# A change to a kernel

A Trainium2 kernel in raw Bass. Each change is traced through the code before it is run; then its result is given, and at the end why.

## The inputs

From the reference program:

~~~python
kernel_name = 'mk_adj_resnorm_d2_adj_r2_01cb90'
~~~

The reference program's inputs, by name, type and shape:

~~~text
x: float32 [128, 128, 128]
adj: float32 [128, 128]
L0_gnn_W1: float32 [256, 128]
L0_gnn_b1: float32 [256]
L0_gnn_g1: float32 [256]
L0_gnn_be1: float32 [256]
L0_gnn_W2: float32 [128, 256]
L0_gnn_b2: float32 [128]
L0_gnn_g2: float32 [128]
L0_gnn_be2: float32 [128]
L1_gnn_Wg0: float32 [128, 128]
L1_gnn_bg0: float32 [128]
L1_gnn_Wg1: float32 [128, 128]
L1_gnn_bg1: float32 [128]
L1_gnn_Wih: float32 [4, 512, 128]
L1_gnn_Whh: float32 [4, 512, 128]
L1_gnn_bih: float32 [4, 512]
L1_gnn_bhh: float32 [4, 512]
~~~

## The kernel

This version passes the check below. Parts that the changes do not touch are left out, as marked.

~~~python
from contextlib import ExitStack
from dataclasses import dataclass
import numpy as np
import concourse.bass as bass
from concourse import mybir
ALU = mybir.AluOpType
ACT = mybir.ActivationFunctionType
AX_X = mybir.AxisListType.X
F32 = mybir.dt.float32
F16 = mybir.dt.float16
P = 128
BANK = 512
CB = BANK // P
GB = 2 * CB
EPS = 1e-5
W_SCALE = 16.0
I, F, G, O = range(4)
T_TILE = 16
@dataclass(frozen=True)
class Unit:
    p: int
    tile: int
    s: int
    @property
    def first(self):
        return self.s == 0
    @property
    def last(self):
        return self.s == self.p - 1
    @property
    def windows(self):
        return min(CB, P // self.p - CB * self.tile)
    @property
    def cols(self):
        return BANK if self.p == 1 else self.windows * P
    @property
    def gates(self):
        return (G, I, O) if self.first else (G, I, F, O)
    def times(self):
        t0 = self.p * CB * self.tile + self.s
        return slice(t0, t0 + self.p * (self.windows - 1) + 1, self.p)
def sources(u):
    if u.p == 3:
        return [Unit(2, min(12 * u.tile + 11, 125) // 8, 1)]
    if u.p == 4:
        return [Unit(2, (16 * u.tile + 15) // 8, 1), Unit(3, min((16 * u.tile + 15) // 12, 10), 2)]
    return []
def late_units():
    at = {}
    for tile in range(16):
        for s in range(2):
            at[Unit(2, tile, s)] = 4.0 * (2 * tile + 2.5 * s)
    for tile in range(11):
        for s in range(3):
            at[Unit(3, tile, s)] = 25.0 + 6.0 * (3 * tile + s)
    for tile in range(8):
        for s in range(4):
            at[Unit(4, tile, s)] = 80.0 + 9.06 * (4 * tile + s) if tile < 4 else 1000.0 + 10 * s + tile
    waiting, order = sorted(at, key=lambda u: (at[u], u.p, u.tile)), []
    while waiting:
        done = set(order)
        for u in waiting:
            needs = sources(u) + ([] if u.first else [Unit(u.p, u.tile, u.s - 1)])
            if all(v in done for v in needs):
                break
        waiting.remove(u)
        order.append(u)
    return order
N_EARLY = 2 * 16
UNITS = [Unit(1, n, 0) for n in range(N_EARLY)] + late_units()
NUMBER = {u: n for n, u in enumerate(UNITS)}
GATE0 = [sum(len(u.gates) for u in UNITS[:n]) for n in range(len(UNITS) + 1)]
PART0 = [sum(not u.first for u in UNITS[:n]) for n in range(len(UNITS) + 1)]
EARLY_RING, LATE_RING = 3, 6
def gate_bank(q):
    return q % EARLY_RING if q < GATE0[N_EARLY] else (q - GATE0[N_EARLY]) % LATE_RING
def ln_slots():
    turns, adds, moments, scalings = {}, {}, {}, {}
    end = len(UNITS) - 1
    def put(table, n, piece):
        table.setdefault(min(n, end), []).append(piece)
    wanted = []
    for tile in range(P // T_TILE):
        ready = max(NUMBER[v] for v in sources(Unit(4, tile, 0))) + 1
        wanted.append((max(ready, NUMBER[Unit(4, tile, 0)]), tile, range(0, 3)))
        wanted.append((NUMBER[Unit(4, tile, 3)] + 1, tile, range(3, 4)))
    free = 0
    for at, tile, rows in sorted(wanted, key=lambda w: w[:2]):
        for r in rows:
            at = free = max(at, free)
            put(turns, at, (tile, r))
            put(adds, at + 1, (tile, r))
            free += 1
        put(moments, at + 1, (tile, rows.start))
        for r in rows:
            put(scalings, at + 3 + (r - rows.start), (tile, r))
    return turns, adds, moments, scalings
TURNS, ADDS, MOMENTS, SCALINGS = ln_slots()
def in_order(table):
    return [piece for n in sorted(table) for piece in table[n]]
TURN_ORDER, ADD_ORDER, MOMENT_ORDER, SCALING_ORDER = (
    in_order(t) for t in (TURNS, ADDS, MOMENTS, SCALINGS))
assert TURN_ORDER == ADD_ORDER
def moment_rows(piece):
    return range(0, 3) if piece[1] == 0 else range(3, 4)
def moment_of(tile, r):
    return MOMENT_ORDER.index((tile, 0 if r < 3 else 3))
def resnorm_gnn_kernel(nc, x, adj, W1, b1, g1, be1, W2, b2, g2, be2,
                       Wg0, bg0, Wg1, bg1, Wih, Whh, bih, bhh, out):
    B = x.shape[0]
    H1 = W1.shape[0] // P
    CHUNKS = B // CB
    GROUPS = B // GB
    GCOLS = GB * P
    PERIODS = Wih.shape[0]
    NG = 4 * PERIODS
    TILES = P // T_TILE
    assert x.shape[1:] == (P, P) and H1 == 2 and B == P and GROUPS == 16 and PERIODS == 4
    x_rows = x.rearrange("b n d -> n b d")
    x1_dram = nc.dram_tensor("x1_scratch", [B, P, P], F32, kind="Internal").ap()
    x1_rows = x1_dram.rearrange("b n d -> n b d")
    with ExitStack() as ctx:
        def sb(name, shape, dt=F32):
            return ctx.enter_context(nc.sbuf_tensor(name, shape, dt))
        def sem(name):
            return ctx.enter_context(nc.semaphore(name))
# ... lines 127 to 129 left out
        minus_half = sb("minus_half", [P, 16])
# ... lines 131 to 155 left out
        hist = store[:, 1, :].bitcast(F16).rearrange("p (s t b) -> p s t b", s=2, b=B)
        slots = store[:, 0, :].rearrange("p (k n) -> p k n", n=GCOLS)
# ... lines 158 to 161 left out
        res = [ring[:, k, :].rearrange("p (b n) -> p b n", b=GB) for k in range(4)]
# ... lines 163 to 166 left out
        def z_slot(g):
            return slots[:, g, :].rearrange("p (b n) -> p b n", b=GB)
        def gnn16(g):
            return slots[:, g, :].bitcast(F16).rearrange("p (s h n) -> p s h n", s=2, h=2)
        CELLS = {2: 3, 3: 3, 4: 4}
        cell_bufs, hid_bufs = {}, {}
        for n, (p, k) in enumerate((p, k) for p, count in CELLS.items() for k in range(count)):
            cell_bufs[p, k] = slots[:, n // 2, n % 2 * BANK:(n % 2 + 1) * BANK]
# ... lines 175 to 186 left out
        N_CONSTS = 8
        W_JOBS = (2 * NG - 4) // 4
        ln_stats = sb("ln_stats", [P, GB, 6])
        ln_mv = sb("ln_mv", [P, 2, 5, GB])
        end_stats = sb("end_stats", [P, 2, 4, CB, 6])
        end_mv = sb("end_mv", [P, 4, 5, 4 * CB])
        ps = ctx.enter_context(nc.psum_tensor("ps", [P, 8, BANK], F32))
        U0, Z, H0, U1, GNN = (3, 4), (5, 6), (7, 3), (4, 5), (6, 7)
        TURN = 6
# ... lines 196 to 209 left out
        z_ready, z_turned, y_ready, y_stats, ln_var, ln_step, ln_rstd, x1_ready = (
            sem(n) for n in ("z_ready", "z_turned", "y_ready", "y_stats", "ln_var", "ln_step", "ln_rstd",
                             "x1_ready"))
# ... lines 213 to 215 left out
        gnn_summed, gnn_hi_done, gnn_lo_done = sem("gnn_summed"), sem("gnn_hi_done"), sem("gnn_lo_done")
        gate_summed, gate_done, cell_part, cell_done, tanh_done, hid_done, hi_done, lo_done = (
            sem(n) for n in ("gate_summed", "gate_done", "cell_part", "cell_done", "tanh_done", "hid_done",
                             "hi_done", "lo_done"))
# ... lines 220 to 224 left out
        def split_weights(job):
            if job < PERIODS:
                return wih[:, :, job * BANK:(job + 1) * BANK]
            return whh[:, :, (job - PERIODS) * BANK:(job - PERIODS + 1) * BANK]
        def wait(eng, semaphore, count):
            if not isinstance(count, int) or count > 0:
                eng.wait_ge(semaphore, count)
        def chunks_by_four(eng, body):
            for c in range(4):
                body(c, c)
            with eng.Fori(1, CHUNKS // 4) as k:
                for q in range(4):
                    body(k * 4 + q, q)
        def columns(buffer, u):
            if u.p == 1:
                return buffer[:, 0:BANK].rearrange("k (t b) -> k t b", b=CB)
            return buffer[:, 0:u.cols].rearrange("k (w b) -> k w b", b=B)
        def unit_input(u, part):
            if u.p == 1:
                return gnn16(u.tile // 2)[:, part, u.tile % 2, :].rearrange("k (t b) -> k t b", b=CB)
            return hist[:, part, u.times(), :]
        def unit_output(u, part):
            if u.p == 1:
                return hist[:, part, :, u.tile * CB:(u.tile + 1) * CB]
            if u.last:
                return hist[:, part, u.times(), :]
            return columns(hid_bufs[u.p, u.tile % CELLS[u.p]][:, part, :], u)
        def unit_cell(n):
            u = UNITS[n]
            if u.p == 1:
                return acts[:, n % 2, G, :]
            return cell_bufs[u.p, u.tile % CELLS[u.p]][:, 0:u.cols]
        block = ctx.enter_context(nc.Block())
        @block.sync
        def _(sp):
            sp.dma_start(adj_n[:], adj).then_inc(ld_adj, 16)
            def load_x(c, slot):
                wait(sp, agg_summed, c - 3)
                sp.dma_start(x_in[:, slot, :].rearrange("p (b d) -> p b d", b=CB),
                             x_rows[:, bass.ds(c * CB, CB), :]).then_inc(x_loaded[slot], 16)
# ... lines 265 to 275 left out
            for k, v in enumerate((bg0, bg1)):
                sp.dma_start(bg_rows[:, k, :], v.rearrange("(a n) -> a n", a=1).broadcast_to([P, P]))\
                    .then_inc(ld_bg, 16)
            sp.dma_start(wg0_sb[:], Wg0).then_inc(ld_wg, 16)
            sp.dma_start(wg1_sb[:], Wg1).then_inc(ld_wg, 16)
            sp.dma_start(lstm_rows[:, 0:NG, :], Wih.rearrange("a (g p) d -> p (a g) d", p=P)).then_inc(ld_lstm, 16)
            sp.dma_start(lstm_rows[:, NG:2 * NG - 4, :],
                         Whh[1:PERIODS].rearrange("a (g p) d -> p (a g) d", p=P)).then_inc(ld_lstm, 16)
# ... lines 284 to 286 left out
            def load_residual(g):
                sp.dma_start(res[g % 4], x_rows[:, g * GB:(g + 1) * GB, :]).then_inc(res_loaded[g % 4], 16)
            def spill(g):
                sp.wait_ge(x1_ready, g + 1)
                sp.dma_start(x1_rows[:, g * GB:(g + 1) * GB, :], res[g % 4]).then_inc(x1_spilled[g % 4], 16)
            sp.wait_ge(chan_summed, H1 * CHUNKS)
            for g in range(4):
                load_residual(g)
            for g in range(GROUPS):
                spill(g)
                if 2 <= g < GROUPS - 2:
                    sp.wait_ge(x1_spilled[(g - 2) % 4], 16 * ((g - 2) // 4 + 1))
                    sp.wait_ge(u0_summed, 2 * (g - 1))
                    load_residual(g + 2)
            def load_x1(tile):
                sp.dma_start(x1_tile[tile % X1_RING], x1_dram[:, tile * T_TILE:(tile + 1) * T_TILE, :])\
                    .then_inc(x1_loaded[tile % X1_RING], 16)
# ... lines 304 to 325 left out
        def _(pool):
# ... lines 327 to 333 left out
            for m in (ident, ident16):
                nc.gpsimd.affine_select(out=m[:], in_=m[:], compare_op=ALU.not_equal, fill=1.0, base=0,
                                        pattern=[[-1, P]], channel_multiplier=1).then_inc(consts_done, 1)
            pool.wait_ge(prep_dve, DEG_STEP)
            nc.gpsimd.tensor_tensor(small[:, 4:5], small[:, 3:4], minus_half[:, 0:1], ALU.pow)\
                .then_inc(dinv_done, 1)
            for n, cols in enumerate((slice(0, H1), slice(H1, H1 + 1))):
                pool.wait_ge(bn_moments, H1 if n == 0 else H1 + 1)
                width = cols.stop - cols.start
                nc.gpsimd.tensor_scalar(bn_rstd[:, cols], mean_var[:, cols, 1], EPS, 1.0, ALU.add, ALU.mult)\
                    .then_inc(bn_rstd_done, 1)
                pool.wait_ge(bn_rstd_done, 2 * n + 1)
                nc.gpsimd.tensor_tensor(bn_rstd[:, cols], bn_rstd[:, cols], minus_half[:, 0:width], ALU.pow)\
                    .then_inc(bn_rstd_done, 1)
            for g in range(GROUPS):
                pool.wait_ge(ln_var, g + 1)
                nc.gpsimd.tensor_tensor(ln_mv[:, g % 2, 4, :], ln_mv[:, g % 2, 3, :], minus_half[:, 0:GB], ALU.pow)\
                    .then_inc(ln_rstd, 1)
            for n, piece in enumerate(MOMENT_ORDER):
                rows = moment_rows(piece)
                cols = slice(rows.start * CB, rows.stop * CB)
                pool.wait_ge(end_var, n + 1)
                nc.gpsimd.tensor_tensor(end_mv[:, piece[0] % 4, 4, cols], end_mv[:, piece[0] % 4, 3, cols],
                                        minus_half[:, 0:CB * len(rows)], ALU.pow).then_inc(end_rstd, 1)
        @block.tensor
        def _(pe):
# ... lines 360 to 363 left out
            for j in range(4):
                last = nc.tensor.transpose(ps[:, 3, j * P:(j + 1) * P], w12_rows[:, j, :], ident[:])
            last.then_inc(prep_pe, 1)
            pe.wait_ge(prep_dve, ADJT_STEP)
            nc.tensor.matmul(ps[:, 2, 0:P], ones[:], adjT[:], start=True, stop=True).then_inc(prep_pe, 1)
# ... lines 369 to 373 left out
            def aggregate(k, j):
                c, q = 4 * k + j, j % 4
                pe.wait_ge(x_loaded[q], 16 * (k + j // 4 + 1))
                wait(pe, agg_copied, c - 1)
                for b in range(CB):
                    last = nc.tensor.matmul(ps[:, q % 2, b * P:(b + 1) * P], x_in[:, q, b * P:(b + 1) * P],
                                            ahatT[:], start=True, stop=True)
                last.then_inc(agg_summed, 1)
            def channels(c, q):
                pe.wait_ge(agg_copied, c + 1)
                wait(pe, chan_stored, H1 * (c - 1))
                for h in range(H1):
                    nc.tensor.matmul(ps[:, 2 + 2 * (q % 2) + h, :], w1T[:, h, :], aggT[:, q % 2, :],
                                     start=True, stop=True).then_inc(chan_summed, 1)
# ... lines 388 to 400 left out
            for job in range(W_JOBS):
                wait(pe, w_lo_done, job - 1)
                for j in range(4):
                    last = nc.tensor.transpose(ps[:, 6 + job % 2, j * P:(j + 1) * P],
                                               lstm_rows[:, job * 4 + j, :], ident[:])
                last.then_inc(w_turned, 1)
            def second_layer(c, q):
                pe.wait_ge(relu_done, H1 * (c + 1))
                wait(pe, out_stored, c - 1)
                for h in range(H1):
                    last = nc.tensor.matmul(ps[:, q % 2, :], w2T[:, h, :], relu1[:, q % 2, h, :],
                                            start=(h == 0), stop=(h == H1 - 1))
                last.then_inc(out_summed, 1)
            chunks_by_four(pe, second_layer)
            def lstm_unit(n):
                u = UNITS[n]
                for v in sources(u):
                    pe.wait_ge(lo_done, NUMBER[v] + 1)
                if u.p == 1:
                    pe.wait_ge(gnn_lo_done, u.tile + 1)
                if u.p == 2 and u.first:
                    pe.wait_ge(lo_done, N_EARLY)
                late_ring = n >= N_EARLY
                for j, gate in enumerate(u.gates):
                    q = GATE0[n] + j
                    freed = q - (LATE_RING if q >= GATE0[N_EARLY] + LATE_RING else EARLY_RING) + 1
                    wait(pe, gate_done, freed)
                    acc = columns(ps[:, gate_bank(q), :], u)
                    col = (4 * (u.p - 1) + gate) * P
                    w_hi, w_lo = wih[:, 0, col:col + P], wih[:, 1, col:col + P]
                    x_hi, x_lo = unit_input(u, 0), unit_input(u, 1)
                    nc.tensor.matmul(acc, w_hi, x_hi, start=True, stop=False)
                    nc.tensor.matmul(acc, w_hi, x_lo, start=False, stop=False)
                    last = nc.tensor.matmul(acc, w_lo, x_hi, start=False, stop=u.first)
                    if not u.first:
                        before = Unit(u.p, u.tile, u.s - 1)
                        col -= 4 * P
                        w_hi, w_lo = whh[:, 0, col:col + P], whh[:, 1, col:col + P]
                        h_hi, h_lo = unit_output(before, 0), unit_output(before, 1)
                        if j == 0:
                            pe.wait_ge(hi_done, NUMBER[before] + 1)
                        nc.tensor.matmul(acc, w_hi, h_hi, start=False, stop=False)
                        nc.tensor.matmul(acc, w_lo, h_hi, start=False, stop=False)
                        if j == 0:
                            pe.wait_ge(lo_done, NUMBER[before] + 1)
                        last = nc.tensor.matmul(acc, w_hi, h_lo, start=False, stop=True)
                    last.then_inc(gate_summed, 1)
            def turn_z(g):
                pe.wait_ge(z_ready, g + 1)
                for h in range(2):
                    wait(pe, y_ready, 2 * (g - 1) + h + 1)
                    if h == 0:
                        wait(pe, u1_copied, 2 * (g - 2))
                    else:
                        wait(pe, gnn_lo_done, 2 * (g - 3) + 1)
                    for b in range(CB):
                        last = nc.tensor.transpose(ps[:, Z[h], b * P:(b + 1) * P], z_slot(g)[:, h * CB + b, :],
                                                   ident[:])
                    last.then_inc(z_turned, 1)
            def mix_u0(g):
                pe.wait_ge(x1_ready, g + 1)
                for h in range(2):
                    wait(pe, h0_copied if h == 0 else u1_copied, 2 * g if h == 0 else 2 * g - 1)
                    for b in range(CB):
                        last = nc.tensor.matmul(ps[:, U0[h], b * P:(b + 1) * P], res[g % 4][:, h * CB + b, :],
                                                adjT[:], start=True, stop=True)
                    last.then_inc(u0_summed, 1)
            def layer_h0(g):
                for h in range(2):
                    pe.wait_ge(u0_copied, 2 * g + h + 1)
                    if h == 0:
                        wait(pe, gnn_lo_done, 2 * g)
                    nc.tensor.matmul(ps[:, H0[h], :], bias_l[:, 0, :], bias_bt[:].rearrange("p b n -> p (b n)"),
                                     start=True, stop=False)
                    nc.tensor.matmul(ps[:, H0[h], :], wg0_sb[:], z_slot(g)[:, h * CB:(h + 1) * CB, :].rearrange(
                        "p b n -> p (b n)"), start=False, stop=True).then_inc(h0_summed, 1)
            def layer_u1(g):
                for h in range(2):
                    pe.wait_ge(h0_copied, 2 * g + h + 1)
                    if h == 1:
                        wait(pe, y_ready, 2 * min(g + 2, GROUPS - 1) + 1)
                    for b in range(CB):
                        last = nc.tensor.matmul(ps[:, U1[h], b * P:(b + 1) * P], h0T[:, h * CB + b, :],
                                                wg1_sb[:], start=True, stop=True)
                    last.then_inc(u1_summed, 1)
            def mix_gnn(g):
                for h in range(2):
                    pe.wait_ge(u1_copied, 2 * g + h + 1)
                    if h == 0:
                        wait(pe, y_ready, 2 * min(g + 2, GROUPS - 1) + 2)
                    nc.tensor.matmul(ps[:, GNN[h], :], bias_l[:, 1, :], bias_tb[:].rearrange("p n b -> p (n b)"),
                                     start=True, stop=False)
                    by_time = ps[:, GNN[h], :].rearrange("p (n b) -> p n b", b=CB)
                    for b in range(CB):
                        last = nc.tensor.matmul(by_time[:, :, b], u1[:, h * CB + b, :], adjT[:],
                                                start=False, stop=(b == CB - 1))
                    last.then_inc(gnn_summed, 1)
            def turn_h(tile, r):
# ... lines 499 to 501 left out
                else:
                    for v in sources(Unit(4, tile, 0)):
                        pe.wait_ge(lo_done, NUMBER[v] + 1)
                wait(pe, end_added, n - 1)
                for m in range(CB):
                    t = tile * T_TILE + 4 * m + r
                    acc = ps[:, TURN + n % 2, m * P:(m + 1) * P]
                    nc.tensor.matmul(acc, hist[:, 0, t, :], ident16[:], start=True, stop=False)
                    last = nc.tensor.matmul(acc, hist[:, 1, t, :], ident16[:], start=False, stop=True)
                last.then_inc(h_turned, 1)
            pe.wait_ge(w_lo_done, W_JOBS)
            pe.wait_ge(out_stored, CHUNKS)
            turn_z(0)
            turn_z(1)
            for g in range(GROUPS):
                if g >= 1:
                    lstm_unit(2 * g - 2)
                mix_u0(g)
                if g + 2 < GROUPS:
                    turn_z(g + 2)
                layer_h0(g)
                if g >= 1:
                    lstm_unit(2 * g - 1)
                layer_u1(g)
                mix_gnn(g)
            lstm_unit(N_EARLY - 2)
            lstm_unit(N_EARLY - 1)
            pe.wait_ge(u1_copied, 2 * GROUPS)
            pe.wait_ge(gnn_lo_done, 2 * GROUPS)
            for n in range(N_EARLY, len(UNITS)):
                lstm_unit(n)
                for tile, r in TURNS.get(n, ()):
                    turn_h(tile, r)
        @block.scalar
        def _(act):
            act.wait_ge(prep_dve, PREP_STEPS)
            def copy_agg(c, q):
                act.wait_ge(agg_summed, c + 1)
                wait(act, chan_summed, H1 * (c - 1))
                nc.scalar.activation(aggT[:, q % 2, :], ps[:, q % 2, :], ACT.Copy).then_inc(agg_copied, 1)
            def store_channels(c, q):
                for h in range(H1):
                    act.wait_ge(chan_summed, H1 * c + h + 1)
                    nc.scalar.activation(store[:, h, bass.ds(c * BANK, BANK)], ps[:, 2 + 2 * (q % 2) + h, :],
                                         ACT.Identity, bias=vec[:, VB1 + h:VB1 + h + 1])\
                        .then_inc(chan_stored, 1)
# ... lines 548 to 564 left out
            def relu_chunk(c, q):
                wait(act, out_summed, c - 1)
                for h in range(H1):
                    nc.scalar.activation(relu1[:, q % 2, h, :], store[:, h, bass.ds(c * BANK, BANK)], ACT.Relu,
                                         bias=bn_shift[:, h:h + 1], scale=bn_scale[:, h:h + 1])\
                        .then_inc(relu_done, 1)
            chunks_by_four(act, relu_chunk)
            act.wait_ge(bn_ready, 2)
            def gates(n):
                u = UNITS[n]
                for j, gate in enumerate(u.gates):
                    q = GATE0[n] + j
                    act.wait_ge(gate_summed, q + 1)
                    if j == 0:
                        wait(act, lo_done, n - 1)
                    row = 4 * (u.p - 1) + gate
                    nc.scalar.activation(acts[:, n % 2, gate, 0:u.cols], ps[:, gate_bank(q), 0:u.cols],
                                         ACT.Tanh if gate == G else ACT.Sigmoid,
                                         bias=gate_bias[:, row:row + 1], scale=1.0 / W_SCALE)\
                        .then_inc(gate_done, 1)
            def tanh_cell(n):
                act.wait_ge(cell_done, n + 1)
                nc.scalar.activation(tanh_c[:, n % 2, 0:UNITS[n].cols], unit_cell(n), ACT.Tanh)\
                    .then_inc(tanh_done, 1)
            def affine_z(g):
                z = slots[:, g, :]
                nc.scalar.activation(z, z, ACT.Identity, bias=bn_shift[:, H1:H1 + 1],
                                     scale=bn_scale[:, H1:H1 + 1]).then_inc(z_ready, 1)
            def copy_u0(g, h):
                act.wait_ge(u0_summed, 2 * g + h + 1)
                nc.scalar.activation(slots[:, g, h * BANK:(h + 1) * BANK], ps[:, U0[h], :], ACT.Copy)\
                    .then_inc(u0_copied, 1)
            def relu_h0(g, h):
                act.wait_ge(h0_summed, 2 * g + h + 1)
                nc.scalar.activation(h0T[:, h * CB:(h + 1) * CB, :].rearrange("p b n -> p (b n)"), ps[:, H0[h], :],
                                     ACT.Relu).then_inc(h0_copied, 1)
            def copy_u1(g, h):
                act.wait_ge(u1_summed, 2 * g + h + 1)
                nc.scalar.activation(u1[:, h * CB:(h + 1) * CB, :].rearrange("p b n -> p (b n)"), ps[:, U1[h], :],
                                     ACT.Copy).then_inc(u1_copied, 1)
            def gnn_hi(g, h):
                act.wait_ge(gnn_summed, 2 * g + h + 1)
                nc.scalar.activation(gnn16(g)[:, 0, h, :], ps[:, GNN[h], :], ACT.Relu).then_inc(gnn_hi_done, 1)
            for g in range(3):
                affine_z(g)
            for g in range(GROUPS):
                if g >= 1:
                    gates(2 * g - 2)
                copy_u0(g, 0)
                copy_u0(g, 1)
                if g >= 1:
                    tanh_cell(2 * g - 2)
                relu_h0(g, 0)
                relu_h0(g, 1)
                if g + 3 < GROUPS:
                    affine_z(g + 3)
                if g >= 1:
                    gates(2 * g - 1)
                copy_u1(g, 0)
                if g >= 1:
                    tanh_cell(2 * g - 1)
                copy_u1(g, 1)
                gnn_hi(g, 0)
                gnn_hi(g, 1)
            for n in range(N_EARLY - 2, len(UNITS)):
                gates(n)
                tanh_cell(n)
        @block.vector
        def _(dve):
            steps = [0]
            def link(instruction):
                instruction.then_inc(prep_dve, 1)
                steps[0] += 1
                dve.wait_ge(prep_dve, steps[0])
# ... lines 639 to 684 left out
            def channel_stats(c, q):
                for h in range(H1):
                    dve.wait_ge(chan_stored, H1 * c + h + 1)
                    nc.vector.bn_stats(st1[:, h, bass.ds(c, 1), :].rearrange("p c s -> p (c s)"),
                                       store[:, h, bass.ds(c * BANK, BANK)]).then_inc(chan_stats, 1)
            chunks_by_four(dve, channel_stats)
            def batch_norm(first, n, rstd_count, gamma, beta, step0):
                cols = slice(first, first + n)
                dve.wait_ge(bn_rstd_done, rstd_count)
                dve.wait_ge(bn_moments, first + n)
                nc.vector.tensor_tensor(bn_scale[:, cols], vec[:, gamma:gamma + n], bn_rstd[:, cols], ALU.mult)\
                    .then_inc(bn_step, 1)
                dve.wait_ge(bn_step, step0 + 1)
                nc.vector.tensor_tensor(bn_shift[:, cols], mean_var[:, cols, 0], bn_scale[:, cols], ALU.mult)\
                    .then_inc(bn_step, 1)
                dve.wait_ge(bn_step, step0 + 2)
                nc.vector.tensor_tensor(bn_shift[:, cols], vec[:, beta:beta + n], bn_shift[:, cols],
                                        ALU.subtract).then_inc(bn_ready, 1)
# ... lines 703 to 712 left out
            def store_out(c, q):
                dve.wait_ge(out_summed, c + 1)
                nc.vector.tensor_scalar(store[:, 0, bass.ds(c * BANK, BANK)], ps[:, q % 2, :],
                                        vec[:, VB2:VB2 + 1], None, ALU.add).then_inc(out_stored, 1)
                dve.wait_ge(out_stored, c + 1)
                nc.vector.bn_stats(st2[:, bass.ds(c, 1), :].rearrange("p c s -> p (c s)"),
                                   store[:, 0, bass.ds(c * BANK, BANK)]).then_inc(out_stats, 1)
# ... lines 720 to 723 left out
            def cell(n):
                u = UNITS[n]
                i, f, gg = (acts[:, n % 2, gate, 0:u.cols] for gate in (I, F, G))
                dve.wait_ge(gate_done, GATE0[n] + 2)
                if u.first:
                    nc.vector.tensor_tensor(unit_cell(n), i, gg, ALU.mult).then_inc(cell_done, 1)
                    return
                c = unit_cell(n)
                nc.vector.tensor_tensor(gg, i, gg, ALU.mult).then_inc(cell_part, 1)
                dve.wait_ge(gate_done, GATE0[n] + 3)
                nc.vector.tensor_tensor(c, f, c, ALU.mult).then_inc(cell_part, 1)
                dve.wait_ge(cell_part, 2 * PART0[n] + 2)
                nc.vector.tensor_tensor(c, gg, c, ALU.add).then_inc(cell_done, 1)
            def hidden(n):
                u = UNITS[n]
                hid = acts[:, n % 2, O, 0:u.cols]
                hi, lo = unit_output(u, 0), unit_output(u, 1)
                dve.wait_ge(gate_done, GATE0[n + 1])
                dve.wait_ge(tanh_done, n + 1)
                nc.vector.tensor_tensor(hid, hid, tanh_c[:, n % 2, 0:u.cols], ALU.mult).then_inc(hid_done, 1)
                dve.wait_ge(hid_done, n + 1)
                nc.vector.tensor_copy(hi, columns(hid, u)).then_inc(hi_done, 1)
                dve.wait_ge(hi_done, n + 1)
                nc.vector.tensor_tensor(lo, columns(hid, u), hi, ALU.subtract).then_inc(lo_done, 1)
            def residual(g):
                dve.wait_ge(res_loaded[g % 4], 16 * (g // 4 + 1))
                for h in range(2):
                    dve.wait_ge(z_turned, 2 * g + h + 1)
                    y = res[g % 4][:, h * CB:(h + 1) * CB, :].rearrange("p b n -> p (b n)")
                    nc.vector.tensor_tensor(y, ps[:, Z[h], :], y, ALU.add).then_inc(y_ready, 1)
            def moments(stats, mv, steps, steps_before, var_done):
                (even, even_m2), (odd, odd_m2) = ((stats[:, :, k], stats[:, :, k + 1]) for k in (1, 4))
                diff, mean, m2, var = (mv[:, k, :] for k in range(4))
                nc.vector.tensor_tensor(diff, even, odd, ALU.subtract).then_inc(steps, 1)
                nc.vector.scalar_tensor_tensor(m2, even_m2, P * EPS, odd_m2, ALU.add, ALU.add).then_inc(steps, 1)
                dve.wait_ge(steps, steps_before + 1)
                nc.vector.scalar_tensor_tensor(mean, diff, -0.5, even, ALU.mult, ALU.add).then_inc(steps, 1)
                nc.vector.scalar_tensor_tensor(var, diff, 0.25, diff, ALU.mult, ALU.mult).then_inc(steps, 1)
                dve.wait_ge(steps, steps_before + 4)
                nc.vector.scalar_tensor_tensor(var, m2, 1.0 / P, var, ALU.mult, ALU.add).then_inc(var_done, 1)
            def x1_moments(g):
                dve.wait_ge(y_ready, 2 * g + 2)
                for b in range(GB):
                    nc.vector.bn_stats(ln_stats[:, b, :], res[g % 4][:, b, :]).then_inc(y_stats, 1)
                dve.wait_ge(y_stats, GB * (g + 1))
                moments(ln_stats[:, :, :], ln_mv[:, g % 2, :, :], ln_step, 4 * g, ln_var)
            def x1_scale(g):
                dve.wait_ge(ln_step, 4 * (g + 1))
                dve.wait_ge(ln_rstd, g + 1)
                for b in range(GB):
                    row = res[g % 4][:, b, :]
                    last = nc.vector.tensor_scalar(row, row, ln_mv[:, g % 2, 1, b:b + 1], ln_mv[:, g % 2, 4, b:b + 1],
                                                   ALU.subtract, ALU.mult)
                last.then_inc(x1_ready, 1)
            def gnn_lo(g):
                for h in range(2):
                    dve.wait_ge(gnn_hi_done, 2 * g + h + 1)
                    nc.vector.scalar_tensor_tensor(gnn16(g)[:, 1, h, :], ps[:, GNN[h], :], 0.0,
                                                   gnn16(g)[:, 0, h, :], ALU.max, ALU.subtract)\
                        .then_inc(gnn_lo_done, 1)
            def end_add(tile, r):
                n = ADD_ORDER.index((tile, r))
                rows = x1_tile[tile % X1_RING].rearrange("p (m r) d -> p r m d", r=4)[:, r, :, :]
                dve.wait_ge(h_turned, n + 1)
                dve.wait_ge(x1_loaded[tile % X1_RING], 16 * (tile // X1_RING + 1))
                nc.vector.tensor_tensor(rows, ps[:, TURN + n % 2, :].rearrange("p (m d) -> p m d", m=CB), rows,
                                        ALU.add).then_inc(end_added, 1)
                dve.wait_ge(end_added, n + 1)
                for m in range(CB):
                    nc.vector.bn_stats(end_stats[:, tile % 2, r, m, :], rows[:, m, :]).then_inc(end_stats_done, 1)
            def end_moments(piece):
                n = MOMENT_ORDER.index(piece)
                tile, rows = piece[0], moment_rows(piece)
                dve.wait_ge(end_stats_done, CB * (ADD_ORDER.index((tile, rows.stop - 1)) + 1))
                cols = slice(rows.start * CB, rows.stop * CB)
                moments(end_stats[:, tile % 2, :, :, :].rearrange("p r m s -> p (r m) s")[:, cols, :],
                        end_mv[:, tile % 4, :, cols], end_step, 4 * n, end_var)
            def end_scale(tile, r):
                n = moment_of(tile, r)
                dve.wait_ge(end_step, 4 * (n + 1))
                dve.wait_ge(end_rstd, n + 1)
                mean, rstd = end_mv[:, tile % 4, 1, :], end_mv[:, tile % 4, 4, :]
                for m in range(CB):
                    row = x1_tile[tile % X1_RING][:, 4 * m + r, :]
                    k = r * CB + m
                    last = nc.vector.tensor_scalar(row, row, mean[:, k:k + 1], rstd[:, k:k + 1],
                                                   ALU.subtract, ALU.mult)
                last.then_inc(end_scaled, 1)
            for g in range(2):
                residual(g)
                x1_moments(g)
            for g in range(2):
                x1_scale(g)
            for g in range(GROUPS):
                if g >= 1:
                    cell(2 * g - 2)
                if g + 2 < GROUPS:
                    residual(g + 2)
                if g >= 1:
                    hidden(2 * g - 2)
                if g + 2 < GROUPS:
                    x1_moments(g + 2)
                if g >= 1:
                    cell(2 * g - 1)
                if g + 2 < GROUPS:
                    x1_scale(g + 2)
                if g >= 1:
                    hidden(2 * g - 1)
                gnn_lo(g)
            for n in range(N_EARLY - 2, len(UNITS)):
                cell(n)
                if n < len(UNITS) - 1:
                    for tile, r in ADDS.get(n, ()):
# ... lines 837 to 849 left out
ADJT_STEP = 1
DEG_STEP = 9
SCALED_STEP = 10
PREP_STEPS = 38
_INS = ['x', 'adj', 'L0_gnn_W1', 'L0_gnn_b1', 'L0_gnn_g1', 'L0_gnn_be1', 'L0_gnn_W2', 'L0_gnn_b2',
        'L0_gnn_g2', 'L0_gnn_be2', 'L1_gnn_Wg0', 'L1_gnn_bg0', 'L1_gnn_Wg1', 'L1_gnn_bg1',
        'L1_gnn_Wih', 'L1_gnn_Whh', 'L1_gnn_bih', 'L1_gnn_bhh']
_OUTS = [((128, 128, 128), 'float32')]
def kernel(**inputs):
# ... lines 859 to 864 left out
    for name in _INS:
        a = _np.ascontiguousarray(inputs[name])
        arrays[f"in_{name}_dram"] = a
        args.append(nc.dram_tensor(f"in_{name}_dram", a.shape, _mybir.dt.from_np(a.dtype), kind="ExternalInput").ap())
    for i, (shape, dtype) in enumerate(_OUTS):
        dt = _mybir.dt.from_np(_np.dtype(dtype))
        args.append(nc.dram_tensor(f"out_{i}_dram", shape, dt, kind="ExternalOutput").ap())
# ... lines 872 to 876 left out
~~~

## The check

Each version is built for the chip and then run in the instruction-level simulator with its race detector on. The run must end, and the outputs must be finite and agree with the reference within bounds. A version can fail by a data race, a semaphore race, a deadlock, NaN or inf, wrong values, a read of memory that it has not written, or a refusal by the build. The simulator fills memory that was never written with NaN and refuses most reads of bytes that still belong to an earlier tile. The race detector takes semaphore waits and drains, with what follows from them, as order. Queue order serves between TensorE's matmuls and transposes, except in the row-tile case below; on another engine it does not order a compute instruction's write after an earlier compute instruction's read, whatever the distance. It also counts as data races, when nothing orders them, two engines on one PSUM bank and 32-partition quadrant, reads included; two matmuls from different row tiles of one tiling mode into one bank and quadrant; and two Pool instructions in which different Q7 cores both read or both write the same 16 partitions, the cores being counted from each operand's start partition. A wait on an engine's compute instruction covers its earlier compute instructions. Most reads of SBUF or PSUM bytes last written under another tensor's name are refused, padding included.

## Change 1, to the kernel above

~~~diff
--- before.py
+++ after.py
@@ -36,15 +36,21 @@
     @property
     def gates(self):
         return (G, I, O) if self.first else (G, I, F, O)
+    @property
+    def blocked(self):
+        return self.p == 1 and self.tile >= N_GROUPED
     def times(self):
         t0 = self.p * CB * self.tile + self.s
         return slice(t0, t0 + self.p * (self.windows - 1) + 1, self.p)
 def sources(u):
+    if u.p == 2:
+        return [Unit(1, N_GROUPED + (8 * u.tile + 7) // 32, 0)]
     if u.p == 3:
         return [Unit(2, min(12 * u.tile + 11, 125) // 8, 1)]
     if u.p == 4:
         return [Unit(2, (16 * u.tile + 15) // 8, 1), Unit(3, min((16 * u.tile + 15) // 12, 10), 2)]
     return []
+N_EARLY, N_GROUPED = 2 * 16, 28
 def late_units():
     at = {}
     for tile in range(16):
@@ -58,7 +64,7 @@
             at[Unit(4, tile, s)] = 80.0 + 9.06 * (4 * tile + s) if tile < 4 else 1000.0 + 10 * s + tile
     waiting, order = sorted(at, key=lambda u: (at[u], u.p, u.tile)), []
     while waiting:
-        done = set(order)
+        done = set(order) | {Unit(1, n, 0) for n in range(N_EARLY)}
         for u in waiting:
             needs = sources(u) + ([] if u.first else [Unit(u.p, u.tile, u.s - 1)])
             if all(v in done for v in needs):
@@ -66,14 +72,22 @@
         waiting.remove(u)
         order.append(u)
     return order
-N_EARLY = 2 * 16
+FILLS = [()] + [(2 * g, 2 * g + 1) for g in range(13)] + [(26,), (27,)]
 UNITS = [Unit(1, n, 0) for n in range(N_EARLY)] + late_units()
 NUMBER = {u: n for n, u in enumerate(UNITS)}
 GATE0 = [sum(len(u.gates) for u in UNITS[:n]) for n in range(len(UNITS) + 1)]
 PART0 = [sum(not u.first for u in UNITS[:n]) for n in range(len(UNITS) + 1)]
 EARLY_RING, LATE_RING = 3, 6
 def gate_bank(q):
-    return q % EARLY_RING if q < GATE0[N_EARLY] else (q - GATE0[N_EARLY]) % LATE_RING
+    return q % EARLY_RING if q < GATE0[N_GROUPED] else (q - GATE0[N_GROUPED]) % LATE_RING
+def gate_before(q):
+    first = GATE0[N_GROUPED]
+    if q < first + EARLY_RING:
+        return q - EARLY_RING
+    return q - LATE_RING if q >= first + LATE_RING else -1
+LN_PIECES = [(0, 0, 4), (0, 4, 8)] + [(g, 0, 8) for g in range(1, 16)]
+def pieces_through(g):
+    return g + 2
 def ln_slots():
     turns, adds, moments, scalings = {}, {}, {}, {}
     end = len(UNITS) - 1
@@ -168,6 +182,7 @@
             return slots[:, g, :].rearrange("p (b n) -> p b n", b=GB)
         def gnn16(g):
             return slots[:, g, :].bitcast(F16).rearrange("p (s h n) -> p s h n", s=2, h=2)
+        last_gnn16 = slots[:, GROUPS - 2:GROUPS, :].bitcast(F16).rearrange("p g (s h n) -> p g s h n", s=2, h=2)
         CELLS = {2: 3, 3: 3, 4: 4}
         cell_bufs, hid_bufs = {}, {}
         for n, (p, k) in enumerate((p, k) for p, count in CELLS.items() for k in range(count)):
@@ -236,14 +251,26 @@
                 for q in range(4):
                     body(k * 4 + q, q)
         def columns(buffer, u):
+            if u.blocked:
+                return buffer[:, 0:BANK].rearrange("k (q t b) -> k t q b", q=4, b=CB)
             if u.p == 1:
                 return buffer[:, 0:BANK].rearrange("k (t b) -> k t b", b=CB)
             return buffer[:, 0:u.cols].rearrange("k (w b) -> k w b", b=B)
+        def gate_columns(buffer, u):
+            if u.blocked:
+                return buffer[:, 0:BANK].rearrange("k (g h n) -> k g h n", g=2, h=2)
+            return columns(buffer, u)
         def unit_input(u, part):
+            if u.blocked:
+                n0 = (u.tile - N_GROUPED) * P
+                return last_gnn16[:, :, part, :, n0:n0 + P]
             if u.p == 1:
                 return gnn16(u.tile // 2)[:, part, u.tile % 2, :].rearrange("k (t b) -> k t b", b=CB)
             return hist[:, part, u.times(), :]
         def unit_output(u, part):
+            if u.blocked:
+                t0 = 32 * (u.tile - N_GROUPED)
+                return hist[:, part, t0:t0 + 32, B - 4 * CB:B].rearrange("k t (q b) -> k t q b", b=CB)
             if u.p == 1:
                 return hist[:, part, :, u.tile * CB:(u.tile + 1) * CB]
             if u.last:
@@ -287,7 +314,7 @@
             def load_residual(g):
                 sp.dma_start(res[g % 4], x_rows[:, g * GB:(g + 1) * GB, :]).then_inc(res_loaded[g % 4], 16)
             def spill(g):
-                sp.wait_ge(x1_ready, g + 1)
+                sp.wait_ge(x1_ready, pieces_through(g))
                 sp.dma_start(x1_rows[:, g * GB:(g + 1) * GB, :], res[g % 4]).then_inc(x1_spilled[g % 4], 16)
             sp.wait_ge(chan_summed, H1 * CHUNKS)
             for g in range(4):
@@ -345,10 +372,22 @@
                 pool.wait_ge(bn_rstd_done, 2 * n + 1)
                 nc.gpsimd.tensor_tensor(bn_rstd[:, cols], bn_rstd[:, cols], minus_half[:, 0:width], ALU.pow)\
                     .then_inc(bn_rstd_done, 1)
-            for g in range(GROUPS):
-                pool.wait_ge(ln_var, g + 1)
-                nc.gpsimd.tensor_tensor(ln_mv[:, g % 2, 4, :], ln_mv[:, g % 2, 3, :], minus_half[:, 0:GB], ALU.pow)\
+            for n, (g, b0, b1) in enumerate(LN_PIECES):
+                mv = ln_mv[:, g % 2, :, :]
+                pool.wait_ge(ln_var, n + 1)
+                nc.gpsimd.tensor_tensor(mv[:, 4, b0:b1], mv[:, 3, b0:b1], minus_half[:, 0:b1 - b0], ALU.pow)\
                     .then_inc(ln_rstd, 1)
+                if g == 0:
+                    continue
+                pool.wait_ge(ln_step, 4 * (n + 1))
+                pool.wait_ge(ln_rstd, n + 1)
+                if g == 1:
+                    pool.wait_ge(x1_ready, n)
+                for b in range(GB):
+                    row = res[g % 4][:, b, :]
+                    last = nc.gpsimd.tensor_scalar(row, row, mv[:, 1, b:b + 1], mv[:, 4, b:b + 1],
+                                                   ALU.subtract, ALU.mult)
+                last.then_inc(x1_ready, 1)
             for n, piece in enumerate(MOMENT_ORDER):
                 rows = moment_rows(piece)
                 cols = slice(rows.start * CB, rows.stop * CB)
@@ -417,15 +456,11 @@
                 for v in sources(u):
                     pe.wait_ge(lo_done, NUMBER[v] + 1)
                 if u.p == 1:
-                    pe.wait_ge(gnn_lo_done, u.tile + 1)
-                if u.p == 2 and u.first:
-                    pe.wait_ge(lo_done, N_EARLY)
-                late_ring = n >= N_EARLY
+                    pe.wait_ge(gnn_lo_done, 2 * GROUPS if u.blocked else u.tile + 1)
                 for j, gate in enumerate(u.gates):
                     q = GATE0[n] + j
-                    freed = q - (LATE_RING if q >= GATE0[N_EARLY] + LATE_RING else EARLY_RING) + 1
-                    wait(pe, gate_done, freed)
-                    acc = columns(ps[:, gate_bank(q), :], u)
+                    wait(pe, gate_done, gate_before(q) + 1)
+                    acc = gate_columns(ps[:, gate_bank(q), :], u)
                     col = (4 * (u.p - 1) + gate) * P
                     w_hi, w_lo = wih[:, 0, col:col + P], wih[:, 1, col:col + P]
                     x_hi, x_lo = unit_input(u, 0), unit_input(u, 1)
@@ -446,8 +481,8 @@
                         last = nc.tensor.matmul(acc, w_hi, h_lo, start=False, stop=True)
                     last.then_inc(gate_summed, 1)
             def turn_z(g):
-                pe.wait_ge(z_ready, g + 1)
                 for h in range(2):
+                    pe.wait_ge(z_ready, 1 + h if g == 0 else g + 2)
                     wait(pe, y_ready, 2 * (g - 1) + h + 1)
                     if h == 0:
                         wait(pe, u1_copied, 2 * (g - 2))
@@ -458,8 +493,8 @@
                                                    ident[:])
                     last.then_inc(z_turned, 1)
             def mix_u0(g):
-                pe.wait_ge(x1_ready, g + 1)
                 for h in range(2):
+                    pe.wait_ge(x1_ready, 1 + h if g == 0 else pieces_through(g))
                     wait(pe, h0_copied if h == 0 else u1_copied, 2 * g if h == 0 else 2 * g - 1)
                     for b in range(CB):
                         last = nc.tensor.matmul(ps[:, U0[h], b * P:(b + 1) * P], res[g % 4][:, h * CB + b, :],
@@ -514,20 +549,19 @@
             turn_z(0)
             turn_z(1)
             for g in range(GROUPS):
-                if g >= 1:
-                    lstm_unit(2 * g - 2)
                 mix_u0(g)
                 if g + 2 < GROUPS:
                     turn_z(g + 2)
                 layer_h0(g)
-                if g >= 1:
-                    lstm_unit(2 * g - 1)
+                for n in FILLS[g][:1]:
+                    lstm_unit(n)
                 layer_u1(g)
+                for n in FILLS[g][1:]:
+                    lstm_unit(n)
                 mix_gnn(g)
-            lstm_unit(N_EARLY - 2)
-            lstm_unit(N_EARLY - 1)
             pe.wait_ge(u1_copied, 2 * GROUPS)
-            pe.wait_ge(gnn_lo_done, 2 * GROUPS)
+            for n in range(N_GROUPED, N_EARLY):
+                lstm_unit(n)
             for n in range(N_EARLY, len(UNITS)):
                 lstm_unit(n)
                 for tile, r in TURNS.get(n, ()):
@@ -586,8 +620,8 @@
                 act.wait_ge(cell_done, n + 1)
                 nc.scalar.activation(tanh_c[:, n % 2, 0:UNITS[n].cols], unit_cell(n), ACT.Tanh)\
                     .then_inc(tanh_done, 1)
-            def affine_z(g):
-                z = slots[:, g, :]
+            def affine_z(g, cols=slice(0, GCOLS)):
+                z = slots[:, g, cols]
                 nc.scalar.activation(z, z, ACT.Identity, bias=bn_shift[:, H1:H1 + 1],
                                      scale=bn_scale[:, H1:H1 + 1]).then_inc(z_ready, 1)
             def copy_u0(g, h):
@@ -605,28 +639,29 @@
             def gnn_hi(g, h):
                 act.wait_ge(gnn_summed, 2 * g + h + 1)
                 nc.scalar.activation(gnn16(g)[:, 0, h, :], ps[:, GNN[h], :], ACT.Relu).then_inc(gnn_hi_done, 1)
-            for g in range(3):
-                affine_z(g)
+            affine_z(0, slice(0, BANK))
+            affine_z(0, slice(BANK, GCOLS))
+            affine_z(1)
+            affine_z(2)
             for g in range(GROUPS):
-                if g >= 1:
-                    gates(2 * g - 2)
                 copy_u0(g, 0)
                 copy_u0(g, 1)
-                if g >= 1:
-                    tanh_cell(2 * g - 2)
+                if g + 3 < GROUPS:
+                    affine_z(g + 3)
                 relu_h0(g, 0)
                 relu_h0(g, 1)
-                if g + 3 < GROUPS:
-                    affine_z(g + 3)
-                if g >= 1:
-                    gates(2 * g - 1)
+                for n in FILLS[g][:1]:
+                    gates(n)
                 copy_u1(g, 0)
-                if g >= 1:
-                    tanh_cell(2 * g - 1)
+                for n in FILLS[g][:1]:
+                    tanh_cell(n)
                 copy_u1(g, 1)
+                for n in FILLS[g][1:]:
+                    gates(n)
+                    tanh_cell(n)
                 gnn_hi(g, 0)
                 gnn_hi(g, 1)
-            for n in range(N_EARLY - 2, len(UNITS)):
+            for n in range(N_GROUPED, len(UNITS)):
                 gates(n)
                 tanh_cell(n)
         @block.vector
@@ -745,12 +780,11 @@
                 nc.vector.tensor_copy(hi, columns(hid, u)).then_inc(hi_done, 1)
                 dve.wait_ge(hi_done, n + 1)
                 nc.vector.tensor_tensor(lo, columns(hid, u), hi, ALU.subtract).then_inc(lo_done, 1)
-            def residual(g):
+            def residual(g, h):
                 dve.wait_ge(res_loaded[g % 4], 16 * (g // 4 + 1))
-                for h in range(2):
-                    dve.wait_ge(z_turned, 2 * g + h + 1)
-                    y = res[g % 4][:, h * CB:(h + 1) * CB, :].rearrange("p b n -> p (b n)")
-                    nc.vector.tensor_tensor(y, ps[:, Z[h], :], y, ALU.add).then_inc(y_ready, 1)
+                dve.wait_ge(z_turned, 2 * g + h + 1)
+                y = res[g % 4][:, h * CB:(h + 1) * CB, :].rearrange("p b n -> p (b n)")
+                nc.vector.tensor_tensor(y, ps[:, Z[h], :], y, ALU.add).then_inc(y_ready, 1)
             def moments(stats, mv, steps, steps_before, var_done):
                 (even, even_m2), (odd, odd_m2) = ((stats[:, :, k], stats[:, :, k + 1]) for k in (1, 4))
                 diff, mean, m2, var = (mv[:, k, :] for k in range(4))
@@ -761,16 +795,20 @@
                 nc.vector.scalar_tensor_tensor(var, diff, 0.25, diff, ALU.mult, ALU.mult).then_inc(steps, 1)
                 dve.wait_ge(steps, steps_before + 4)
                 nc.vector.scalar_tensor_tensor(var, m2, 1.0 / P, var, ALU.mult, ALU.add).then_inc(var_done, 1)
-            def x1_moments(g):
-                dve.wait_ge(y_ready, 2 * g + 2)
-                for b in range(GB):
+            def x1_moments(n):
+                g, b0, b1 = LN_PIECES[n]
+                dve.wait_ge(y_ready, 2 * g + b1 // CB)
+                for b in range(b0, b1):
                     nc.vector.bn_stats(ln_stats[:, b, :], res[g % 4][:, b, :]).then_inc(y_stats, 1)
-                dve.wait_ge(y_stats, GB * (g + 1))
-                moments(ln_stats[:, :, :], ln_mv[:, g % 2, :, :], ln_step, 4 * g, ln_var)
-            def x1_scale(g):
-                dve.wait_ge(ln_step, 4 * (g + 1))
-                dve.wait_ge(ln_rstd, g + 1)
-                for b in range(GB):
+                if g >= 2:
+                    dve.wait_ge(x1_ready, pieces_through(g - 2))
+                dve.wait_ge(y_stats, GB * g + b1)
+                moments(ln_stats[:, b0:b1, :], ln_mv[:, g % 2, :, b0:b1], ln_step, 4 * n, ln_var)
+            def x1_scale(n):
+                g, b0, b1 = LN_PIECES[n]
+                dve.wait_ge(ln_step, 4 * (n + 1))
+                dve.wait_ge(ln_rstd, n + 1)
+                for b in range(b0, b1):
                     row = res[g % 4][:, b, :]
                     last = nc.vector.tensor_scalar(row, row, ln_mv[:, g % 2, 1, b:b + 1], ln_mv[:, g % 2, 4, b:b + 1],
                                                    ALU.subtract, ALU.mult)
@@ -809,28 +847,25 @@
                     last = nc.vector.tensor_scalar(row, row, mean[:, k:k + 1], rstd[:, k:k + 1],
                                                    ALU.subtract, ALU.mult)
                 last.then_inc(end_scaled, 1)
-            for g in range(2):
-                residual(g)
-                x1_moments(g)
-            for g in range(2):
-                x1_scale(g)
+            residual(0, 0)
+            x1_moments(0)
+            residual(0, 1)
+            x1_moments(1)
+            x1_scale(0)
+            residual(1, 0)
+            residual(1, 1)
+            x1_scale(1)
+            x1_moments(2)
             for g in range(GROUPS):
-                if g >= 1:
-                    cell(2 * g - 2)
                 if g + 2 < GROUPS:
-                    residual(g + 2)
-                if g >= 1:
-                    hidden(2 * g - 2)
-                if g + 2 < GROUPS:
-                    x1_moments(g + 2)
-                if g >= 1:
-                    cell(2 * g - 1)
-                if g + 2 < GROUPS:
-                    x1_scale(g + 2)
-                if g >= 1:
-                    hidden(2 * g - 1)
+                    residual(g + 2, 0)
+                    residual(g + 2, 1)
+                    x1_moments(g + 3)
+                for n in FILLS[g]:
+                    cell(n)
+                    hidden(n)
                 gnn_lo(g)
-            for n in range(N_EARLY - 2, len(UNITS)):
+            for n in range(N_GROUPED, len(UNITS)):
                 cell(n)
                 if n < len(UNITS) - 1:
                     for tile, r in ADDS.get(n, ()):
~~~

### Trace

1. The diff, hunk by hunk.
- `blocked`, `N_GROUPED = 28`: units of p == 1 with tiles 28..31 get another column layout. `sources` gains a p == 2 case.
- `late_units` seeds `done`. `FILLS` assigns units 0..27 to groups.
- `gate_bank` and `gate_before`: the six-bank ring starts at GATE0[28].
- `LN_PIECES`, `pieces_through`: group 0 is normalised in two halves.
- `last_gnn16`, `columns`, `gate_columns`, `unit_input`, `unit_output`: new views of slots 14 and 15, PSUM, acts and hist.
- SP: `spill` waits for another x1_ready count.
- Pool: scales groups 1..15 and increments x1_ready.
- PE: new waits in `lstm_unit`, `turn_z` and `mix_u0`; new order.
- ACT: `affine_z(0)` in halves; new order.
- DVE: `residual` per half, `x1_moments` and `x1_scale` per piece; new order.

2. Does the blocked layout carry the right elements? `last_gnn16[:, :, part, :, n0:n0+P]` is [128, 2, 2, 128] in order g, h, n, with n = (t b), because `mix_gnn` writes `p (n b)` with b=4. Unit 28 takes n 0..127, times 0..31; unit 31 takes 384..511, times 96..127. `gate_columns` gives [128, 2, 2, 128] over one 512-column bank, so the shapes match. `columns` reads the bank order as `(q t b)` with q=4, t=32, b=4, where q = 2g+h. The output `hist[:, part, t0:t0+32, 112:128]` viewed `t (q b)` puts chunk 28+q at batches 112+4q. Group 14 half 0 is chunk 28. The mapping is right, and every operand has the partition plus three dims.

3. Are all slots read by unit 28 written? It waits `gnn_lo_done` ≥ 32, and each `gnn_lo` waits on its `gnn_hi_done`, so both parts of slots 14 and 15 are in place. That wait closes it.

4. PSUM banks for units 28..31. GATE0[28]=84, GATE0[32]=96. q=84..86 take banks 0..2; `gate_before` gives 81..83, the previous users (81%3=0). q=87..89 take banks 3..5 with no gate wait. Who used these? U0/H0 on bank 3 and U1 on banks 4, 5 are read by ACT before the last `copy_u1`; PE waits `u1_copied` 32. Z on bank 5 is read by DVE before the last `gnn_lo`; `gnn_lo_done` 32 covers it. q=90 waits for 84, and q=96 uses bank 0 after q=90. TURN banks 6 and 7 follow the same gnn wait. Closed.

5. The removed `pe.wait_ge(lo_done, N_EARLY)`: what replaces it? Unit(2, 0, ·) waits for unit 28 (lo_done 29) and reads times 0..7. Tile 3 has source 28 (31//32=0), tile 4 has 29, tile 15 has 31 (127//32=3). Units 0..27 are covered by DVE order under that wait. Unit 29 writing times 32..63 meanwhile touches other bytes. p 3 and 4 name p 2 units whose DVE work comes after unit 31. Cell buffers in slots 0..4 are written only after `gate_done` of late units, after PE read those slots. Closed by the new `sources` case. Other residents of the slots are partly left out.

6. LayerNorm counts. Pieces: n=0 (0,0,4), n=1 (0,4,8), n=2 group 1, n=16 group 15. y_ready waits: 1, 2, 4, ..., 32. y_stats waits: 4, 8, 16, ..., 128, as 8g+b1 gives. ln_step starts at 4n, and Pool waits 4(n+1). x1_ready: DVE gives 1 and 2, Pool gives g+2. At n=2 Pool waits `x1_ready, n` = 2 before it may give 3, so two engines cannot mix increments. `pieces_through(15)` = 17 is the last value. The counts agree.

7. Reuse of `ln_mv[:, g % 2]`. Group 2 overwrites group 0's means after x1_ready 2; group 3 waits 3, group 15 waits 15 (group 13). Pool's pow into row 4 for group g could overtake its own reads of group g-2 as scalars. It waits `ln_var`, which comes from a DVE instruction behind that x1_ready wait, so it is ordered. `ln_stats` is rewritten by `bn_stats` only after the previous `moments` passed `steps_before + 4`, which completes its reads.

8. Pool's in-place scaling of res. The input comes from `residual`, awaited by y_ready; `bn_stats` reads are awaited by y_stats; both precede the `ln_var` increment Pool waits on. The pow result is awaited by `ln_rstd` n+1 and the mean by ln_step. Operands are SBUF fp32, pointer scalars [P,1]; every instruction starts at partition 0, so each core keeps its partitions, as the Trainium skill's GPSIMD page describes. `spill` and `mix_u0` wait g+2, reached only by the last row's instruction. `load_residual(g+2)` still waits for the spill of g-2 and u0_summed 2(g-1).

9. The split affine. z_ready: group 0 gives 1 and 2, group g gives g+2. `turn_z(2)` waits 4, provided before the ACT loop. `turn_z(g+2)` in trip g needs `affine_z` of trip g-1. Fine.

10. Deadlock at the start. DVE: `residual(0,0)`, moments 0, `residual(0,1)`, moments 1, `x1_scale(0)` on ln_rstd 1, then residual(1). PE's `turn_z(1)` waits y_ready 1 and 2, both given already. `mix_u0(0)` waits x1_ready 1 and 2. No cycle.

11. A middle trip, g=5, fills (8, 9). PE: mix_u0(5), turn_z(7), layer_h0, unit 8, layer_u1, unit 9, mix_gnn. ACT: copies, affine 8, relus, gates 8, copy_u1(0), tanh 8, copy_u1(1), gates 9, tanh 9, gnn_hi. DVE: residual 7, moments for group 7, units 8 and 9, gnn_lo(5). Unit 8 needs gnn_lo_done 9, given in trip 4. turn_z(7) half 1 needs gnn_lo_done 9, also given. Moments of group 7 need x1_ready 7, group 5, whose moments were in trip 3. tanh 9 needs cell 9, after hidden 8, after tanh 8 already issued. gates 9 waits lo_done 8, so units 0..7 are done. Every awaited event lies earlier.

12. The last trips. Trip 13 calls `x1_moments(16)`, index 16 of 17. FILLS has 1+13+2 = 16 entries; trips 14 and 15 take units 26 and 27. Then all engines run from `N_GROUPED`. GNN banks: the waits in `layer_h0` (gnn_lo_done 2g) and `mix_gnn` stay, so moving the units after them drops no guard. acts and tanh_c keep `lo_done, n - 1`.

13. Left-out parts include the x1 tile loads, turn_h's head and the tail. Nothing printed shows them depending on the moved order, and units 30 and 31 read slot 15 earlier too.

14. Weighing: no fault was found. The riskiest new access is Pool's in-place scaling of `res` with means from `ln_mv`, closed by `dve.wait_ge(x1_ready, pieces_through(g - 2))` with Pool's waits on `ln_var`, `ln_step` and `ln_rstd`. The blocked reads of slots 14 and 15 are closed by the wait for `2 * GROUPS`. The forecast is a pass, with leftover doubt over the slots' hidden reuse.

Verdict before the run: it passes the check (chance of passing: 85 in 100).

### Result

The version passed the check. It also gave the right result on a Trainium2 chip.

## Why change 1 passed

A near version deadlocked:

~~~text
DeadlockException: Deadlock detected!
simulate(): machine quiescent with 20 timeline(s) still parked — deadlock:
  core 0 I-2071: parked on SemWait { wait: SyncWait { sync_type: semaphore, id: 162, ant_name: Some("lo_done"), wait_mode: sem_ge_imm, wait_value: Some(74), wait_reg: None }, receive_overhead_ns: 12 }
  core 0 I-213: parked on SemWait { wait: SyncWait { sync_type: semaphore, id: 175, ant_name: Some("end_scaled"), wait_mode: sem_ge_imm, wait_value: Some(1), wait_reg: None }, receive_overhead_ns: 0 }
[cut]
~~~

From that version to this one:

~~~diff
--- before.py
+++ after.py
@@ -65,5 +65,5 @@
     waiting, order = sorted(at, key=lambda u: (at[u], u.p, u.tile)), []
     while waiting:
-        done = set(order)
+        done = set(order) | {Unit(1, n, 0) for n in range(N_EARLY)}
         for u in waiting:
             needs = sources(u) + ([] if u.first else [Unit(u.p, u.tile, u.s - 1)])
~~~

The place that could most easily break is the order built by `late_units`. Change 1 gives every p == 2 unit a source, `Unit(1, N_GROUPED + (8 * u.tile + 7) // 32, 0)`, but `waiting` holds only p 2, 3 and 4. The line `done = set(order) | {Unit(1, n, 0) for n in range(N_EARLY)}` makes those sources count as done.

With `done = set(order)`, no p == 2 unit can ever qualify. The `for` then ends without `break`, `u` is the last of `waiting`, and `waiting.remove(u)` takes the latest unit first. Late unit 32 becomes `Unit(4, 7, 3)`. Its first source, `Unit(2, 15, 1)` (time 130), comes behind 41 units with later times: 16 of p 4 from tile 4 on, 10 of p 4 before it, 15 of p 3. Its number is 32 + 41 = 73, so PE waits `lo_done` ≥ 74. The message parks on exactly that value.

The rule is the code's: `lo_done` rises by one per unit in `UNITS` order, so a unit may only wait for earlier ones. Unit 32 waits for unit 73, which PE has yet to issue. The parked `end_scaled` ≥ 1 is likely the output side waiting downstream. In the passing version the sources precede their users. Its run on the chip gave the right result.

The trace in hindsight. Step 5 came nearest: it checked that the new sources stand in for the removed `lo_done` wait, taking the late order for granted. Step 1 noted that `late_units` "seeds `done`", and no later step ran that loop, so the real risk was left open although the forecast held. Step 13 rested on left-out lines (x1 tile loads, head of `turn_h`, tail). The pass in the simulator and on the chip settles the doubt over the slots' hidden reuse for this check's inputs.

To carry over. When a change adds a dependency to a function that also feeds a scheduling loop, run that loop by hand: check that the new prerequisite can enter its `done` set, and what a `for` that never reaches `break` then picks.
